# A change to a kernel

A Trainium2 kernel in raw Bass for eight cores. Each change is traced through the code before it is run; then its result is given, and at the end why.

## The inputs

From the reference program:

~~~python
kernel_name = 'mk_seq_postln_d1_jaxref_2048_ff2b0a'
def setup_inputs(seed: int = 0):
    np.random.seed(seed)
    _w = jnp.asarray
    def _L0_attn_setup():
        import jax, jax.numpy as jnp
        import numpy as np
        H = 16
        KVH = 4
        D = 128
        HID = 2048
        EPS = 1e-06
        GROUPS = H // KVH
        def elu_plus_one(x):
            return jax.nn.elu(x) + 1.0
        def _repeat_kv(x, b, s):
            x = x.reshape(b, s, KVH, 1, D)
            x = jnp.broadcast_to(x, (b, s, KVH, GROUPS, D))
            return x.reshape(b, s, H * D)
        def _split_heads(x, b, s, nh):
            return x.reshape(b, s, nh, D).transpose(0, 2, 1, 3)
        key = jax.random.key(seed)
        ks = jax.random.split(key, 8)
        s = 0.02
        return {'hidden_states': jax.random.normal(ks[0], (2, 4096, HID), jnp.float32), 'Wq': jax.random.normal(ks[1], (H * D, HID), jnp.float32) * s, 'bq': jnp.zeros((H * D,), jnp.float32), 'Wk': jax.random.normal(ks[2], (KVH * D, HID), jnp.float32) * s, 'bk': jnp.zeros((KVH * D,), jnp.float32), 'Wv': jax.random.normal(ks[3], (KVH * D, HID), jnp.float32) * s, 'bv': jnp.zeros((KVH * D,), jnp.float32), 'Wo': jax.random.normal(ks[4], (HID, H * D), jnp.float32) * s}
    _L0_attn_in = _L0_attn_setup()
    def _L0_ffn_setup():
        import jax, jax.numpy as jnp
        import numpy as np
        D_MODEL = 2048
        D_FF = 8192
        def absmean_quant(w):
            scale = jnp.mean(jnp.abs(w))
            mask = (jnp.abs(w) >= scale * 0.7).astype(w.dtype)
            return jnp.sign(w) * mask
        key = jax.random.key(seed)
        k_x, k_w1, k_w2 = jax.random.split(key, 3)
        x = jax.random.normal(k_x, (4, 4096, D_MODEL), dtype=jnp.float32)
        w1 = jax.random.normal(k_w1, (D_FF, D_MODEL), dtype=jnp.float32)
        b1 = jnp.zeros((D_FF,), dtype=jnp.float32)
        w2 = jax.random.normal(k_w2, (D_MODEL, D_FF), dtype=jnp.float32)
        b2 = jnp.zeros((D_MODEL,), dtype=jnp.float32)
        return {'x': x, 'w1': w1, 'b1': b1, 'w2': w2, 'b2': b2}
    _L0_ffn_in = _L0_ffn_setup()
    _d = {
        "L0_attn_hidden_states": _L0_attn_in["hidden_states"],
        "L0_attn_Wq": _L0_attn_in["Wq"],
        "L0_attn_bq": _L0_attn_in["bq"],
        "L0_attn_Wk": _L0_attn_in["Wk"],
        "L0_attn_bk": _L0_attn_in["bk"],
        "L0_attn_Wv": _L0_attn_in["Wv"],
        "L0_attn_bv": _L0_attn_in["bv"],
        "L0_attn_Wo": _L0_attn_in["Wo"],
        "L0_ffn_w1": _L0_ffn_in["w1"],
        "L0_ffn_b1": _L0_ffn_in["b1"],
        "L0_ffn_w2": _L0_ffn_in["w2"],
        "L0_ffn_b2": _L0_ffn_in["b2"],
    }
    _x0 = _d["L0_attn_hidden_states"]
    _d["L0_attn_hidden_states"] = jax.random.normal(jax.random.fold_in(jax.random.key(seed), 1), (4, 4096, 2048), dtype=_x0.dtype)
    del _x0
    return _d
~~~

## The kernel

This version passes the check below. Parts that the changes do not touch are left out, as marked.

~~~python
import contextlib
import numpy as np
import concourse.bass as bass
import concourse.mybir as mybir
from concourse.bass_utils import run_bass_kernel_spmd
F32 = mybir.dt.float32
BF16 = mybir.dt.bfloat16
FP8 = mybir.dt.float8e4
AF = mybir.ActivationFunctionType
ALU = mybir.AluOpType
EPS_ATTN = 1e-6
EPS_LN = 1e-5
# ... lines 13 to 15 left out
C07 = float(np.float32(0.7))
KB = 1024
NSC = 32
# ... lines 19 to 51 stand in the diff
ITEMS += [(c, g) for c in range(2, NCH) for g in range(4)]
# ... lines 53 to 64 stand in the diff
    es = contextlib.ExitStack()
    def din(name, shape):
        return nc.dram_tensor(name, shape, F32, kind="ExternalInput").ap()
# ... lines 68 to 73 left out
    w1h = din("w1h", [64, 128, 2048])
# ... lines 75 to 77 left out
    bv = din("bv", [128, 512])
    b1 = din("b1", [128, 64])
# ... lines 80 to 88 stand in the diff
    RW = nc.alloc_sbuf_tensor("RW", [128, 16384], BF16)
    MA = nc.alloc_sbuf_tensor("MA", [128, 4096], F32)
    MB = nc.alloc_sbuf_tensor("MB", [128, 4096], F32)
# ... lines 92 to 98 stand in the diff
    ident = nc.alloc_sbuf_tensor("ident", [128, 128], BF16).ap()
    kvsb = nc.alloc_sbuf_tensor("kvsb", [128, 512], BF16).ap()
# ... lines 101 to 103 left out
    b1_sb = nc.alloc_sbuf_tensor("b1_sb", [128, 64], F32).ap()
# ... lines 105 to 111 left out
    c_eps_ln = nc.alloc_sbuf_tensor("c_eps_ln", [128, 1], F32).ap()
    PBt = [nc.alloc_psum_tensor(f"PB{i}", [128, 512], F32) for i in range(8)]
    PB = [t.ap() for t in PBt]
# ... lines 115 to 119 left out
    def x_quarter(blk, q):
        base = r3 if blk < 4 else r1
# ... lines 122 to 127 left out
    def stage(j):
        return maf[:, j * 2048:(j + 1) * 2048] if j < 2 else mbf[:, 0:2048]
# ... lines 130 to 163 left out
    def wo_sb(ic, g):
        base, o = (rw, 0) if g < 2 else (r1, 0)
        o += ic * 1024 + (g % 2) * 512
        return base[:, o:o + 512]
    def wo_pair(half, pr):
        base, o = (rw, 0) if half == 0 else (r1, 0)
        return base[:, o + pr * 2048: o + (pr + 1) * 2048]
# ... lines 171 to 174 left out
    x1bf = mbb[:, 6144:8192]
    def w1q_sb(k):
        return mc8[:, (k % 4) * 2048:(k % 4 + 1) * 2048]
    def zt(i):
        return mcf[:, 2048 + (i % 2) * 512: 2048 + (i % 2 + 1) * 512]
    def w2q_sb(s, g, q):
# ... lines 181 to 200 stand in the diff
    def st_all(c):
        return stats[:, (c % 8) * 24:(c % 8 + 1) * 24]
    def sem(name):
        return es.enter_context(nc.semaphore(name))
    def sems(name, n):
        return [sem(f"{name}{i}") for i in range(n)]
    d_bq, d_b1, d_bk, d_bv, d_b2 = [sem(n) for n in ("d_bq", "d_b1", "d_bk", "d_bv", "d_b2")]
    d_wk, d_wv, d_x0 = sems("d_wk", 4), sems("d_wv", 4), sems("d_x0_", 4)
    d_x = sems("d_x", 8)
    d_st = sems("d_st", 3)
    d_h = sems("d_h", 3)
# ... lines 212 to 236 stand in the diff
    N_ST = [sum(w_slot(b) == j for b in range(NW_FULL)) for j in range(3)]
    def w_tile(i):
        return w1h[i] if i < 64 else w2h[(i - 64) // 16, (i - 64) % 16]
    def w_half(u):
        return w_tile(NW_FULL + u // 2)[:, (u % 2) * 1024:(u % 2 + 1) * 1024]
# ... lines 242 to 247 left out
    def sync_program(e):
        e.dma_start(out=bk1bc, in_=bk).then_inc(d_bk, 16)
        e.dma_start(out=bvbc, in_=bv).then_inc(d_bv, 16)
# ... lines 251 to 256 stand in the diff
            e.dma_start(out=stage(w_slot(i)), in_=w_tile(i)).then_inc(d_st[w_slot(i)], 16)
        for i in range(NW_ATT):
            load_w(i)
        e.wait_ge(t_q, 61)
        e.dma_start(out=yslot(0), in_=xres[0]).then_inc(d_yi[0], 16)
        e.dma_start(out=yslot(1), in_=xres[1]).then_inc(d_yi[1], 16)
        load_w(NW_ATT)
        load_w(NW_ATT + 1)
# ... lines 265 to 280 stand in the diff
            elif u == 2:
                e.wait_ge(t_tr, 2 * NCH)
# ... lines 283 to 301 stand in the diff
                e.wait_ge(a_abs, NW_ALL)
# ... lines 303 to 337 stand in the diff
        for q in range(4):
            e.dma_start(out=rw[:, q * 2048:(q + 1) * 2048], in_=wkh[q]).then_inc(d_wk[q], 16)
            e.dma_start(out=x_quarter(0, q), in_=xb[0, q]).then_inc(d_x0[q], 16)
        for q in range(4):
            e.dma_start(out=rw[:, 8192 + q * 2048: 8192 + (q + 1) * 2048],
                        in_=wvh[q]).then_inc(d_wv[q], 16)
        e.memset(ident, 1.0).then_inc(p_id)
        e.wait_ge(p_id, 1)
        e.affine_select(ident, ident, pattern=[[-1, 128]], compare_op=ALU.is_equal, fill=0.0,
                        base=0, channel_multiplier=1).then_inc(p_id)
# ... lines 348 to 361 left out
        for pr in range(8):
            if pr % 4 == 0:
                e.wait_ge(t_q, 55 + 3 * (pr // 4))
            e.dma_start(out=wo_pair(1, pr), in_=woh[1, pr]).then_inc(d_wo[1], 16)
        e.wait_ge(d_b2, 16)
        for c in range(NCH):
            e.wait_ge(v_xb, c + 1)
            e.tensor_tensor(yslot(c), yslot(c), b2bc, ALU.add).then_inc(p_b2)
            e.wait_ge(p_b2, c + 1)
            e.dma_start(out=x1s[c], in_=yslot(c)).then_inc(d_x1[c % 3], 16)
# ... lines 372 to 388 stand in the diff
                        in_=w2q_sb(0, g, q)).then_inc(d_w2s[g % 2], 16)
        def store_z(s, g, c):
            i = s * 32 + g * 8 + c
            e.wait_ge(v_z, i + 1)
# ... lines 393 to 428 left out
    def tensor_program(e):
        def kv_products(sc):
            e.wait_ge(v_sk, sc + 1)
            e.wait_ge(v_sv, sc + 1)
            for h in range(4):
                ins = e.matmul(PB[4 + h][:, 0:129], sk_sb(sc)[:, h * 128:(h + 1) * 128],
# ... lines 435 to 437 left out
        for sc in range(NSC):
            blk, cc = sc // 4, sc % 4
# ... lines 440 to 444 left out
            for dc in range(16):
# ... lines 446 to 448 left out
                ins = e.matmul(PB[sc % 2], xs(blk % 4, dc)[:, cc * 128:(cc + 1) * 128], wk_sb(dc),
# ... lines 450 to 455 left out
            for dc in range(16):
                if sc == 0 and dc % 4 == 0:
                    e.wait_ge(d_wv[dc // 4], 16)
                ins = e.matmul(PB[2 + sc % 2], xs(blk % 4, dc)[:, cc * 128:(cc + 1) * 128], wv_sb(dc),
# ... lines 460 to 476 left out
        for n, (ic, t) in enumerate(QORD):
# ... lines 478 to 481 left out
            for dc in range(16):
                ins = e.matmul(PB[n % 3], wq_sb(ic)[:, dc * 128:(dc + 1) * 128], x_own(t, dc),
# ... lines 484 to 487 left out
        def transposes(c):
            e.wait_ge(v_xb, c + 1)
            if c == 0:
                e.wait_ge(a_l, 64)
                e.wait_ge(p_id, 2)
            for half in range(2):
                if c >= 1:
                    e.wait_ge(a_x1T, 2 * c - 1 + half)
                for j in range(8):
                    dc = half * 8 + j
                    ins = e.transpose(PBb[5 + half][:, j * 128:(j + 1) * 128],
                                      x1bf[:, dc * 128:(dc + 1) * 128], ident)
                ins.then_inc(t_tr)
        def threshold(no, bank):
            e.wait_ge(v_thr, N_THR[no] + no + 2)
            e.matmul(PB[bank][:, 0:1], ones, thr[:, 6:7], start=True, stop=True).then_inc(t_thr)
        for i, (c, g) in enumerate(ITEMS):
# ... lines 505 to 509 left out
            else:
                e.wait_ge(v_y, i - 3)
            if i == 4:
                e.wait_ge(d_wo[1], 128)
            if g == 0 and c % 4 == 0:
                e.wait_ge(v_at, QORD.index((15, c // 4)) + 1)
            for ic in range(16):
                ins = e.matmul(PB[WO_BANK[i % 4]], attn_chunk(c, ic), wo_sb(ic, g),
                               start=(ic == 0), stop=(ic == 15))
            ins.then_inc(t_wo)
            if i < 2:
                qkv(62 + i)
# ... lines 522 to 564 stand in the diff
                    for q in range(16):
                        if P == 0:
                            if s == 0:
# ... lines 568 to 589 stand in the diff
            for q in range(16):
                if c == 0 and q % 4 == 0:
# ... lines 592 to 598 stand in the diff
    def vector_program(e):
        e.memset(c_none, -1.0).then_inc(v_init)
# ... lines 601 to 603 left out
        for sc in range(2):
            e.memset(sv_sb(sc), 1.0).then_inc(v_init)
        e.wait_ge(d_bk, 16)
        e.tensor_scalar(bk1bc, bk1bc, 1.0, None, ALU.add).then_inc(v_init)
        e.wait_ge(d_bq, 16)
        e.tensor_scalar(bq1_sb, bq_sb, 1.0, None, ALU.add).then_inc(v_init)
# ... lines 610 to 612 left out
        for sc in range(NSC):
# ... lines 614 to 646 left out
        def make_threshold(no):
            b = N_THR[no] + no
            if no == 0:
                e.wait_ge(a_abs, 64)
                res = wres[:, 0:64]
                e.tensor_scalar(res, wsum[:, 0:64], -K2048, None, ALU.add).then_inc(v_thr)
            else:
                nf = NW_FULL - 64
                res = wres
                e.wait_ge(a_abs, NW_ALL)
                e.tensor_scalar(res[:, 0:nf], wsum[:, 64:NW_FULL], -K2048, None, ALU.add).then_inc(v_thr)
                e.tensor_scalar(res[:, nf:], wsum[:, NW_FULL:], -K2048 / 2, None, ALU.add).then_inc(v_thr)
# ... lines 659 to 665 stand in the diff
            e.wait_ge(v_thr, b + 4)
            e.tensor_scalar(thr[:, 2 * no:2 * no + 1], thr[:, 2 * no + 1:2 * no + 2], -1.0, None,
                            ALU.mult).then_inc(v_thr)
            e.wait_ge(v_thr, b + 5)
        def ternary(dst, src, no, nb, signal):
            if nb >= 1:
                e.wait_ge(*last_tern[0])
            e.tensor_single_scalar(b8t, src, thr[:, 2 * no:2 * no + 1], ALU.is_le,
                                   saturate=False).then_inc(v_b)
            e.wait_ge(v_b, nb + 1)
            e.scalar_tensor_tensor(dst, src, thr[:, 2 * no + 1:2 * no + 2], b8t,
                                   ALU.is_ge, ALU.subtract, saturate=False).then_inc(signal)
# ... lines 678 to 686 stand in the diff
            r = g * 16 + q
            e.wait_ge(d_st[r % 3], w2_load_no(r))
            if g >= 1:
                if q == 0:
                    e.wait_ge(d_w2s[(g - 1) % 2], 256 * ((g - 1) // 2 + 1))
                if q < 15:
# ... lines 693 to 700 stand in the diff
            c, g = ITEMS[j]
            e.wait_ge(v_y, j + 1)
            e.bn_stats(st(c, g), yslot(c)[:, g * 512:(g + 1) * 512]).then_inc(v_bn)
            if j in ENDS:
                e.wait_ge(v_bn, j + 1)
                if c >= 2:
                    e.wait_ge(a_rs, c - 1)
                e.bn_aggr(mv[:, 2 * (c % 2):2 * (c % 2) + 2], st_all(c)).then_inc(v_ag)
        def finish_chunk(c):
            e.wait_ge(a_rs, c + 1)
            e.tensor_scalar(yslot(c), yslot(c), mv[:, 2 * (c % 2):2 * (c % 2) + 1],
                            rstd[:, c % 2:c % 2 + 1], ALU.subtract, ALU.mult).then_inc(v_x1)
# ... lines 713 to 718 left out
        for i, (c, g) in enumerate(ITEMS):
# ... lines 720 to 725 left out
            e.tensor_tensor(y, PB[WO_BANK[i % 4]], y, ALU.add).then_inc(v_y)
# ... lines 727 to 732 left out
            if i == THR1_ITEM - 1:
                make_threshold(0)
            if i in PRE_ITEM:
# ... lines 736 to 746 stand in the diff
            e.wait_ge(t_z, i + 1)
            e.wait_ge(d_zt[i % 2], 16 * (i // 2 + 1))
            e.tensor_tensor(zt(i), PB[F2_BANK[c // 4][c % 4]], zt(i), ALU.add).then_inc(v_z)
            e.wait_ge(v_z, i + 1)
# ... lines 751 to 756 stand in the diff
            tern_w2(0, q)
        for c in range(4):
            evict_z(0, 0, c)
        for g in range(4):
            if g < 3:
                for q in range(12):
                    tern_w2(g + 1, q)
            for c in range(4, 8):
                evict_z(0, g, c)
            if g < 3:
                for q in range(12, 16):
                    tern_w2(g + 1, q)
# ... lines 769 to 771 left out
        e.wait_ge(v_lt, 8)
        e.wait_ge(a_rs2, 1)
        for c in range(8):
# ... lines 775 to 781 stand in the diff
        for c in range(8):
            i = 56 + c
            e.wait_ge(t_z, i + 1)
            e.wait_ge(d_zb[c % 3], 32 * (c // 3 + 1))
            zg = zbuf(c % 3)[:, 1536:2048]
            e.tensor_tensor(zg, PB[F2_BANK[c // 4][c % 4]], zg, ALU.add).then_inc(v_z)
            e.wait_ge(v_z, i + 1)
            e.bn_stats(st(c, 3), zg).then_inc(v_bz)
            e.wait_ge(v_bz, i + 1)
            e.bn_aggr(mv[:, 2 * c:2 * c + 2], st_all(c)).then_inc(v_lt)
            e.wait_ge(v_lt, 8 + c + 1)
# ... lines 793 to 795 left out
    def scalar_program(e):
# ... lines 797 to 800 left out
        def abs_half(u):
            e.wait_ge(d_h[u % 3], 16 * (u // 3 + 1))
            i = NW_FULL + u
            e.activation(stage_half(u), stage_half(u), AF.Abs, accum_out=wsum[:, i:i + 1]).then_inc(a_abs)
        e.wait_ge(v_init, 6)
        for sc in range(NSC):
# ... lines 807 to 835 left out
        def chunk_rstd(c):
# ... lines 837 to 841 left out
            e.activation(lnv[:, c % 2:c % 2 + 1], mv[:, 2 * (c % 2) + 1:2 * (c % 2) + 2], AF.Ln,
                         bias=c_eps_ln).then_inc(a_ls)
# ... lines 844 to 860 left out
        def rstd_all():
            e.wait_ge(v_lt, 8)
            e.wait_ge(v_x1, NCH)
            e.activation(lnv, mv.rearrange("p (c two) -> p c two", two=2)[:, :, 1], AF.Ln,
                         bias=c_eps_ln).then_inc(a_ls2)
            e.wait_ge(a_ls2, 1)
            e.activation(rstd, lnv, AF.Exp, scale=-0.5).then_inc(a_rs2)
        def load_x1r(s, g, c):
            i = s * 32 + g * 8 + c
            if i == 0:
                for j in range(3):
                    e.wait_ge(d_x1[j], 16 * (6 if j == 0 else 5))
                e.wait_ge(v_thr, N_THR[2])
            if i >= 2:
# ... lines 875 to 907 stand in the diff
                            in_=x1s[8 + c, :, 1536:2048]).then_inc(d_zb[c % 3], 16)
        for c in range(8):
            e.wait_ge(v_lt, 8 + c + 1)
            e.wait_ge(v_ln, 8)
            e.activation(lnv[:, c:c + 1], mv[:, 2 * c + 1:2 * c + 2], AF.Ln, bias=c_eps_ln).then_inc(a_ls2)
            e.wait_ge(a_ls2, 2 + c)
            e.activation(rstd[:, c:c + 1], lnv[:, c:c + 1], AF.Exp, scale=-0.5).then_inc(a_rs2)
# ... lines 915 to 929 left out
def kernel(L0_attn_hidden_states, L0_attn_Wq, L0_attn_bq, L0_attn_Wk,
# ... lines 931 to 951 left out
    for c in range(8):
        b, half = c // 2, c % 2
# ... lines 954 to 966 left out
    for c in range(8):
        b, half = c // 2, c % 2
        outp[b, half * 2048:(half + 1) * 2048, :] = res.results[c]["out"]
    return outp
~~~

## The check

Each version is built for the chip and then run in the instruction-level simulator with its race detector on. The run must end, and the outputs must be finite and agree with the reference within bounds. A version can fail by a data race, a semaphore race, a deadlock, NaN or inf, wrong values, a read of memory that it has not written, or a refusal by the build. The simulator fills memory that was never written with NaN and refuses most reads of bytes that still belong to an earlier tile.

## Change 1, to the kernel above

~~~diff
--- before.py
+++ after.py
@@ -19,33 +19,30 @@
 NCH = 16
 NFC = 64
 W_KV0 = 6
-NW_KV = 32
-NW_Q = 40
-NW_WO = 24
+NW_KV = 22
+NW_Q = 32
+NW_WO = 14
 NW_ATT = NW_KV + NW_Q
 NW_FULL = NW_ATT + NW_WO
-NW_ALL = NW_FULL + 2 * (128 - NW_FULL)
-NW_HALF = NW_ALL - NW_FULL
+NW_HALF = 2 * (128 - NW_FULL)
+NW_ALL = NW_FULL + NW_HALF
 NW_COL2 = NW_ALL - 64
+NU = 64
+NU_CL = 4
+THR2_QUAD = 58
 def w_behind_kv(sc):
-    if sc < W_KV0:
-        return range(0)
-    a = sc - W_KV0 + max(0, sc - 26)
-    return range(a, a + (2 if sc >= 26 else 1))
+    a = sc - W_KV0
+    return range(a, a + 1) if 0 <= a < NW_KV else range(0)
 def w_behind_q(n):
-    a = NW_KV + n // 2 + (n + 1) // 8
-    return range(a, NW_KV + (n + 1) // 2 + (n + 2) // 8)
+    return range(NW_KV + n // 2, NW_KV + (n + 1) // 2)
 def w_behind_wo(i):
-    if i < 40:
-        return range(NW_ATT + (i + 1) // 2, NW_ATT + (i + 2) // 2)
-    a = NW_ATT + 20 + (i - 44) // 6
-    return range(a, a + 1) if i in (44, 50, 56, 62) else range(0)
-def w_behind_f(k):
-    return range(min(NW_HALF, 3 * k // 2), min(NW_HALF, 3 * (k + 1) // 2))
+    a = NW_ATT + i // 3
+    return range(a, a + 1) if i % 3 == 0 and i < 3 * NW_WO else range(0)
+def w_behind_u(u):
+    n = THR2_QUAD - 2
+    return range(NW_HALF * min(u, n) // n, NW_HALF * min(u + 1, n) // n)
 def w_slot(i):
-    if i < NW_ATT:
-        return i % 2
-    return (i - NW_ATT) % 3 if i < NW_ATT + 20 else 2
+    return i % 2 if i < NW_ATT else (i - NW_ATT) % 3
 QORD = [(ic, t) for ic in range(13) for t in range(4)]
 QORD += [(ic, t) for t in range(4) for ic in range(13, 16)]
 ITEMS = [(0, 0), (0, 1), (1, 0), (1, 1), (0, 2), (0, 3), (1, 2), (1, 3)]
@@ -53,12 +50,11 @@
 LAST = {c: ITEMS.index((c, 3)) for c in range(NCH)}
 ENDS = {i: c for c, i in LAST.items()}
 WO_BANK = [7, 1, 2, 0]
-F1_BANK = [(3, 4), (1, 2), (7, 0), (5, 6)]
-F2_BANK = [[3, 4, 1, 2], [7, 0, 5, 6]]
-THR1_ITEM = 10
+CL_BANK = [[3, 1, 2, 0], [4, 7, 5, 6], [0, 1, 2, 3], [4, 5, 6, 7]]
+F2_BANK = [[4, 5, 6, 7], [0, 1, 2, 3]]
+THR1_ITEM = 34
 W1_PRE = 4
 PRE_ITEM = [48, 52, 56, 60]
-THR2_STEP = 45
 W2_PRE = 3
 def build_nc():
     nc = bass.Bass("TRN2", target_bir_lowering=False)
@@ -80,9 +76,8 @@
     b2 = din("b2", [128, 2048])
     out = nc.dram_tensor("out", [2048, 2048], F32, kind="ExternalOutput").ap()
     x1s = nc.dram_tensor("x1s", [16, 128, 2048], F32, kind="Internal").ap()
-    x1td = nc.dram_tensor("x1td", [2, 128, 8192], BF16, kind="Internal").ap()
+    hd = nc.dram_tensor("hd", [2, 2, 128, 64 * 512], BF16, kind="Internal").ap()
     zs = nc.dram_tensor("zs", [16, 128, 2048], F32, kind="Internal").ap()
-    w1qd = nc.dram_tensor("w1qd", [64, 128, 2048], FP8, kind="Internal").ap()
     w2qd = nc.dram_tensor("w2qd", [4, 128, 64 * 512], FP8, kind="Internal").ap()
     R1 = nc.alloc_sbuf_tensor("R1", [128, 32768], BF16)
     R3 = nc.alloc_sbuf_tensor("R3", [128, 32768], BF16)
@@ -92,7 +87,7 @@
     MC = nc.alloc_sbuf_tensor("MC", [128, 3072], F32)
     r1, r1f = R1.ap(), R1.bitcast(F32).ap()
     r3, r3f, r38 = R3.ap(), R3.bitcast(F32).ap(), R3.bitcast(FP8).ap()
-    rw = RW.ap()
+    rw, rwf, rw8 = RW.ap(), RW.bitcast(F32).ap(), RW.bitcast(FP8).ap()
     maf, mab = MA.ap(), MA.bitcast(BF16).ap()
     mbf, mbb, mb8 = MB.ap(), MB.bitcast(BF16).ap(), MB.bitcast(FP8).ap()
     mcf, mcb, mc8 = MC.ap(), MC.bitcast(BF16).ap(), MC.bitcast(FP8).ap()
@@ -181,20 +176,39 @@
         if s == 0 and g == 0 and q < W2_PRE:
             return mb8[:, (10 + 2 * q) * KB:(12 + 2 * q) * KB]
         return r38[:, q * 2048:(q + 1) * 2048]
-    def hid(fc):
-        if fc < 16:
-            return rw[:, fc * 1024:(fc + 1) * 1024]
-        if fc < 48:
-            return r1[:, (fc - 16) * 1024:(fc - 15) * 1024]
-        return r3[:, 16384 + (fc - 48) * 1024: 16384 + (fc - 47) * 1024]
-    def x1T(s, t, dc):
-        if s == 0:
-            base, o = r3, t * 8192
-        else:
-            base, o = (mab if t == 0 else mbb), 0
-        return base[:, o + dc * 512: o + (dc + 1) * 512]
-    def zre(c):
-        return r3f[:, (c % 3) * 2048:(c % 3 + 1) * 2048]
+    def w_half_block(fc, hf):
+        return w1q_sb(fc)[:, hf * 1024:(hf + 1) * 1024]
+    def w_sum(j, i):
+        o = (j % 2) * 5120 + i * 1024
+        return rw8[:, o:o + 1024]
+    def xblk(P, hf, th):
+        o = (2 * P + th) * 8192 + hf * 4096
+        return r3[:, o:o + 4096]
+    def xsum(P, i):
+        o = (P * 3 + i) * 4096
+        return r1[:, o:o + 4096]
+    def tq(u, i):
+        o = 2560 + ((u % 2) * 4 + i) * 512
+        return rwf[:, o:o + 512]
+    def hb(P, half, par):
+        base, o = (rw, 13312) if P == 0 else (r1, 30720)
+        o += half * 1024 + par * 512
+        return base[:, o:o + 512]
+    def hb_half(P, half):
+        base, o = (rw, 13312) if P == 0 else (r1, 30720)
+        return base[:, o + half * 1024: o + (half + 1) * 1024]
+    def hid(fc, half):
+        if half == 0:
+            o = (24576 + fc * 512) if fc < 12 else (fc - 12) * 512 if fc < 60 else 30720 + (fc - 60) * 512
+            return r1[:, o:o + 512]
+        if fc < 32:
+            return rw[:, fc * 512:(fc + 1) * 512]
+        return r3[:, 16384 + (fc - 32) * 512: 16384 + (fc - 31) * 512]
+    def hid_rows(a, b, half):
+        base, o = (r1, (24576 + a * 512) if a < 12 else (a - 12) * 512 if a < 60 else 30720) if half == 0 else (
+            (rw, a * 512) if a < 32 else (r3, 16384 + (a - 32) * 512))
+        return base[:, o:o + (b - a) * 512]
+    zre = stage
     zbuf = stage
     def st(c, g):
         return stats[:, (c % 8) * 24 + g * 6:(c % 8) * 24 + (g + 1) * 6]
@@ -212,25 +226,46 @@
     d_wq = sems("d_wq", 3)
     d_wo = sems("d_wo", 2)
     d_yi, d_y, d_x1 = sems("d_yi", 3), sems("d_y", 3), sems("d_x1_", 3)
-    d_w1s, d_w2s = sems("d_w1s", 4), sems("d_w2s", 2)
-    d_sp = sem("d_sp")
-    d_x1t = sems("d_x1t", 2)
+    d_w2s = sems("d_w2s", 2)
+    d_hs = sems("d_hs", 4)
+    d_ha, d_hb = sems("d_ha", 4), sems("d_hb", 4)
     d_zt, d_zs = sems("d_zt", 2), sems("d_zs", 2)
     d_zl, d_o1, d_zb, d_o2 = sems("d_zl", 3), sems("d_o1_", 3), sems("d_zb", 3), sems("d_o2_", 3)
-    d_w1l = sems("d_w1l", 4)
     d_w2l = sems("d_w2l", 4)
-    t_k, t_v, t_kv, t_q, t_n, t_qk, t_wo, t_tr, t_thr, t_h, t_w2, t_z = [
+    t_k, t_v, t_kv, t_q, t_n, t_qk, t_wo, t_tr, t_thr, t_cl, t_m, t_w2, t_z = [
         sem(n) for n in ("t_k", "t_v", "t_kv", "t_q", "t_n", "t_qk", "t_wo", "t_tr", "t_thr",
-                         "t_h", "t_w2", "t_z")]
+                         "t_cl", "t_m", "t_w2", "t_z")]
     (v_init, v_kb, v_sk, v_sv, v_kvev, v_m, v_sq, v_at, v_y, v_bn, v_ag, v_x1, v_xb, v_thr,
-     v_b, v_w1, v_w2, v_z, v_bz, v_ln, v_lt) = [
+     v_b, v_w1, v_w2, v_z, v_bz, v_ln, v_lt, v_bs, v_q) = [
         sem(n) for n in ("v_init", "v_kb", "v_sk", "v_sv", "v_kvev", "v_m", "v_sq", "v_at", "v_y",
                          "v_bn", "v_ag", "v_x1", "v_xb", "v_thr", "v_b", "v_w1", "v_w2", "v_z",
-                         "v_bz", "v_ln", "v_lt")]
-    a_e, a_abs, a_eq, a_l, a_r, a_x1T, a_ls, a_rs, a_h, a_ls2, a_rs2 = [
+                         "v_bz", "v_ln", "v_lt", "v_bs", "v_q")]
+    a_e, a_abs, a_eq, a_l, a_r, a_x1T, a_ls, a_rs, a_h, a_c, a_ls2, a_rs2 = [
         sem(n) for n in ("a_e", "a_abs", "a_eq", "a_l", "a_r", "a_x1T", "a_ls", "a_rs", "a_h",
-                         "a_ls2", "a_rs2")]
-    p_id, p_b2 = sem("p_id"), sem("p_b2")
+                         "a_c", "a_ls2", "a_rs2")]
+    p_id, p_b2, p_bs, p_q, p_c = [sem(n) for n in ("p_id", "p_b2", "p_bs", "p_q", "p_c")]
+    M1, M4, M5, M6, M7, M2, M3 = range(1, 8)
+    def n_m(u, i):
+        return 7 * (u - NU_CL) + i
+    C1, C4, C5 = 1, 2, 3
+    def n_c(u, i):
+        return 3 * (u - NU_CL) + i
+    VD, VG, VH, VF, VC21, VC12 = range(1, 7)
+    def n_q(u, i):
+        return 6 * (u - NU_CL) + i
+    HF, H21, H12, H22 = range(1, 5)
+    def n_h(u, i):
+        return 4 * u + i
+    def n_hs(j):
+        return 16 * (j + 1)
+    Q5, Q1, Q6, Q7, Q2 = range(1, 6)
+    def n_qs(j, i):
+        return 5 * (j - NU_CL // 2) + i
+    def n_pc(u):
+        return 2 * (u - NU_CL) + 2
+    def m_bank(u, i):
+        return (n_m(u, i) - 1) % 8
+    THR2_BANK = m_bank(THR2_QUAD, M7)
     N_THR = [0, 5, 11]
     N_W = [16 * (1 + sum(w_slot(b) == w_slot(i) for b in range(i))) for i in range(NW_FULL)]
     W_PREV = [max([b for b in range(i) if w_slot(b) == w_slot(i)], default=-1) for i in range(NW_FULL)]
@@ -251,6 +286,10 @@
         e.dma_start(out=bq_sb, in_=bq).then_inc(d_bq, 16)
         e.dma_start(out=b1_sb, in_=b1).then_inc(d_b1, 16)
         e.wait_ge(t_k, W_KV0 - 1)
+        def load_hid(P, half, a, b, signal):
+            e.wait_ge(d_hs[2 * P + half], n_hs((b - 1) // 2))
+            e.dma_start(out=hid_rows(a, b, half),
+                        in_=hd[P, half, :, a * 512:b * 512]).then_inc(signal, 16)
         def load_w(i):
             if W_PREV[i] >= 0:
                 e.wait_ge(a_abs, W_PREV[i] + 1)
@@ -265,16 +304,14 @@
         e.wait_ge(t_q, 64)
         e.dma_start(out=yslot(2), in_=xres[2]).then_inc(d_yi[2], 16)
         e.dma_start(out=b2bc, in_=b2).then_inc(d_b2, 16)
-        for i in range(NW_ATT + 2, NW_ATT + 21):
+        for i in range(NW_ATT + 2, NW_FULL):
             load_w(i)
-        for k in range(W1_PRE):
-            if k < 2:
-                e.wait_ge(a_abs, NW_ATT + 19 + k)
+        def load_w1(k):
+            if k >= 2:
+                e.wait_ge(v_w1, k - 1)
             else:
-                e.wait_ge(v_w1, k - 1)
+                e.wait_ge(a_abs, NW_FULL - 1 + k)
             e.dma_start(out=stage(k % 2), in_=w1h[k]).then_inc(d_st[k % 2], 16)
-            if k >= 1:
-                load_w(NW_ATT + 20 + k)
         def load_half(u):
             if u < 2:
                 e.wait_ge(a_abs, NW_FULL)
@@ -283,19 +320,20 @@
             else:
                 e.wait_ge(a_abs, NW_FULL + u - 2)
             e.dma_start(out=stage_half(u), in_=w_half(u)).then_inc(d_h[u % 3], 16)
-        for k in range(W1_PRE, NFC):
-            e.wait_ge(v_w1, k - 1)
-            e.dma_start(out=stage(k % 2), in_=w1h[k]).then_inc(d_st[k % 2], 16)
-            if k == W1_PRE:
-                load_half(0)
-                load_half(1)
-            if k == W1_PRE + 1:
-                load_half(2)
-            if k >= 6:
-                for u in w_behind_f(k - 6):
-                    if u + 3 < NW_HALF:
-                        load_half(u + 3)
-        for r in range(64):
+        for k in range(5):
+            load_w1(k)
+        for h in range(3):
+            load_half(h)
+        for u in range(NU):
+            if 5 + u < NFC and u >= 1:
+                load_w1(4 + u)
+            for h in w_behind_u(u - 1) if u >= 1 else ():
+                if h + 3 < NW_HALF:
+                    load_half(h + 3)
+            if u == 32:
+                load_hid(0, 0, 0, 12, d_ha[0])
+        load_w1(NFC - 1)
+        def load_w2(r):
             if r < 2:
                 e.wait_ge(v_w1, 63 + r)
             elif r == 2:
@@ -303,35 +341,47 @@
             else:
                 e.wait_ge(v_w2, r - 2)
             e.dma_start(out=stage(r % 3), in_=w2h[r // 16, r % 16]).then_inc(d_st[r % 3], 16)
-        for j in range(4):
-            e.wait_ge(d_w1s[j], 16 * 16)
-        e.wait_ge(t_h, 128)
-        for k in range(4):
-            e.dma_start(out=w1q_sb(k), in_=w1qd[k]).then_inc(d_w1l[k % 4], 16)
-        e.wait_ge(v_w2, 64)
-        e.wait_ge(d_sp, 32)
-        e.dma_start(out=mab, in_=x1td[0]).then_inc(d_x1t[0], 16)
-        e.wait_ge(t_z, 4)
-        e.dma_start(out=mbb, in_=x1td[1]).then_inc(d_x1t[1], 16)
-        for k in range(4, NFC):
-            e.wait_ge(t_h, 128 + 2 * (k - 3))
-            e.dma_start(out=w1q_sb(k), in_=w1qd[k]).then_inc(d_w1l[k % 4], 16)
-            if k == 40:
-                e.wait_ge(d_w2s[0], 16 * 32)
-                e.wait_ge(d_w2s[1], 16 * 32)
-                for j in range(3):
-                    e.wait_ge(d_o1[j], 16 * (3 if j < 2 else 2))
-                for u in range(4):
-                    e.dma_start(out=r38[:, u * 8192:(u + 1) * 8192],
-                                in_=w2qd[0, :, u * 8192:(u + 1) * 8192]).then_inc(d_w2l[u], 16)
+        for r in range(3):
+            load_w2(r)
+        e.wait_ge(t_m, n_m(62, M3))
+        load_hid(0, 0, 12, 36, d_ha[1])
+        load_w2(3)
+        e.wait_ge(t_m, n_m(63, M3))
+        load_hid(0, 0, 36, 60, d_ha[2])
+        load_w2(4)
+        e.wait_ge(d_hs[2], n_hs(31))
+        e.wait_ge(d_hs[3], n_hs(31))
+        load_hid(0, 0, 60, 64, d_ha[3])
+        e.wait_ge(v_q, n_q(63, VC12))
+        e.wait_ge(p_c, n_pc(63))
+        e.wait_ge(a_h, n_h(63, H22))
+        e.wait_ge(d_hs[1], n_hs(31))
+        for i in range(4):
+            load_w2(5 + i)
+            load_hid(0, 1, 16 * i, 16 * i + 16, d_hb[i])
+        for r in range(9, 64):
+            load_w2(r)
+        e.wait_ge(t_z, 28)
+        load_hid(1, 0, 0, 12, d_ha[0])
+        load_hid(1, 0, 12, 36, d_ha[1])
+        load_hid(1, 0, 36, 60, d_ha[2])
+        load_hid(1, 0, 60, 64, d_ha[3])
+        def reload_w2(g, qt):
+            if qt < 3:
+                e.wait_ge(t_w2, 15 * (3 + g) + 4 * (qt + 1))
+            else:
+                e.wait_ge(t_z, 8 * (4 + g))
+            e.dma_start(out=r38[:, qt * 8192:(qt + 1) * 8192],
+                        in_=w2qd[g, :, qt * 8192:(qt + 1) * 8192]).then_inc(d_w2l[qt], 16)
+        e.wait_ge(d_w2s[0], 16 * 32)
+        e.wait_ge(d_w2s[1], 16 * 32)
+        for qt in range(4):
+            reload_w2(0, qt)
+        for i in range(4):
+            load_hid(1, 1, 16 * i, 16 * i + 16, d_hb[i])
         for g in range(1, 4):
-            for u in range(4):
-                if u < 3:
-                    e.wait_ge(t_w2, 45 + 15 * (g - 1) + 4 * (u + 1))
-                else:
-                    e.wait_ge(t_z, 32 + 8 * g)
-                e.dma_start(out=r38[:, u * 8192:(u + 1) * 8192],
-                            in_=w2qd[g, :, u * 8192:(u + 1) * 8192]).then_inc(d_w2l[u], 16)
+            for qt in range(4):
+                reload_w2(g, qt)
         for j in range(3):
             e.wait_ge(d_o2[j], 16 * (3 if j < 2 else 2))
     def gpsimd_program(e):
@@ -372,17 +422,41 @@
             if c + 3 < NCH:
                 e.wait_ge(d_x1[c % 3], 16 * (c // 3 + 1))
                 e.dma_start(out=yslot(c + 3), in_=xres[c + 3]).then_inc(d_y[c % 3], 16)
-            if c == 13:
-                for k in range(W1_PRE):
-                    e.wait_ge(v_w1, k + 1)
-                    e.dma_start(out=w1qd[k], in_=w1q_sb(k)).then_inc(d_w1s[k % 4], 16)
-                e.wait_ge(a_x1T, 24)
-                e.dma_start(out=x1td[0], in_=r3[:, 16384:24576]).then_inc(d_sp, 16)
+            if c == 14:
+                e.wait_ge(t_wo, 64)
+                e.tensor_tensor(xsum(0, 1), xblk(0, 0, 0), xblk(0, 0, 1), ALU.add).then_inc(p_bs)
         e.wait_ge(a_x1T, 32)
-        e.dma_start(out=x1td[1], in_=r3[:, 24576:32768]).then_inc(d_sp, 16)
-        for k in range(W1_PRE, NFC):
-            e.wait_ge(v_w1, k + 1)
-            e.dma_start(out=w1qd[k], in_=w1q_sb(k)).then_inc(d_w1s[k % 4], 16)
+        e.wait_ge(d_x1[0], 16 * 6)
+        e.tensor_tensor(xsum(1, 1), xblk(1, 0, 0), xblk(1, 0, 1), ALU.add).then_inc(p_bs)
+        def sum_block(j, i):
+            a11, a12 = w_half_block(2 * j, 0), w_half_block(2 * j, 1)
+            a21, a22 = w_half_block(2 * j + 1, 0), w_half_block(2 * j + 1, 1)
+            if i == Q5:
+                e.wait_ge(v_w1, 2 * j + 1)
+                if j >= 4:
+                    e.wait_ge(t_m, n_m(2 * (j - 2) + 1, M3))
+                e.tensor_tensor(w_sum(j, 0), a11, a12, ALU.add, saturate=False).then_inc(p_q)
+            else:
+                if i == Q1:
+                    e.wait_ge(v_w1, 2 * j + 2)
+                x, y, op, k = {Q1: (a11, a22, ALU.add, 1), Q6: (a21, a11, ALU.subtract, 2),
+                               Q7: (a12, a22, ALU.subtract, 3), Q2: (a21, a22, ALU.add, 4)}[i]
+                e.tensor_tensor(w_sum(j, k), x, y, op, saturate=False).then_inc(p_q)
+        def last_sums(u):
+            e.wait_ge(v_q, n_q(u, VC12))
+            e.tensor_tensor(tq(u, 3), tq(u, 3), tq(u, 2), ALU.add).then_inc(p_c)
+            e.wait_ge(p_c, n_pc(u) - 1)
+            e.tensor_tensor(tq(u, 3), tq(u, 3), tq(u, 1), ALU.subtract).then_inc(p_c)
+        for i in (Q5, Q1, Q6, Q7, Q2):
+            sum_block(2, i)
+        for u in range(NU_CL, NU):
+            j, P = u // 2, u % 2
+            if u > NU_CL:
+                last_sums(u - 1)
+            if j + 1 < 32:
+                for i in (Q5,) if P == 0 else (Q1, Q6, Q7, Q2):
+                    sum_block(j + 1, i)
+        last_sums(NU - 1)
         def store_w2(g, q):
             e.wait_ge(v_w2, g * 16 + q + 1)
             e.dma_start(out=w2qd[g, :, q * 2048:(q + 1) * 2048],
@@ -522,43 +596,82 @@
             if i - 4 in ENDS:
                 transposes(ENDS[i - 4])
             if i == THR1_ITEM:
-                e.wait_ge(v_at, 64)
                 threshold(0, 4)
+        for u in range(NU_CL):
+            j, P = u // 2, u % 2
+            e.wait_ge(v_w1, 2 * j + 2)
+            for o, (th, par) in enumerate(((0, 0), (0, 1), (1, 0), (1, 1))):
+                if u == 0:
+                    e.wait_ge(v_y, (60, 62, 63, 64)[o])
+                    e.wait_ge(a_x1T, 16)
+                if u == 1:
+                    if o == 0:
+                        e.wait_ge(v_thr, N_THR[1])
+                        e.wait_ge(a_x1T, 24)
+                    if o == 2:
+                        e.wait_ge(a_x1T, 32)
+                if u >= 2:
+                    e.wait_ge(a_h, 4 * (u - 2) + 4)
+                for dc in range(16):
+                    ins = e.matmul(PB[CL_BANK[u][o]], w1q_sb(2 * j + par)[:, dc * 128:(dc + 1) * 128],
+                                   xblk(P, dc // 8, th)[:, (dc % 8) * 512:(dc % 8 + 1) * 512],
+                                   start=(dc == 0), stop=(dc == 15))
+                ins.then_inc(t_cl)
+                if u == 0 and o == 2:
+                    transposes(15)
+        def product(u, i, w, x):
+            for dc in range(8):
+                ins = e.matmul(PB[m_bank(u, i)], w[:, dc * 128:(dc + 1) * 128], x[:, dc * 512:(dc + 1) * 512],
+                               start=(dc == 0), stop=(dc == 7))
+            ins.then_inc(t_m)
+        for u in range(NU_CL, NU):
+            j, P = u // 2, u % 2
+            first = u == NU_CL
+            if u == THR2_QUAD:
+                e.wait_ge(v_q, n_q(u - 1, VH))
+                threshold(1, THR2_BANK)
+            if P == 0:
+                e.wait_ge(p_q, n_qs(j, Q1))
+            if u < NU_CL + 2:
+                e.wait_ge(v_bs, 2 * P + 2)
+            if first:
+                e.wait_ge(a_h, 12)
+            elif u >= NU_CL + 2:
+                e.wait_ge(v_q, n_q(u - 2, VC12))
+            product(u, M1, w_sum(j, 1), xsum(P, 0))
+            if u < NU_CL + 2:
+                e.wait_ge(v_bs, 4 + 2 * P + 2)
+            if not first:
+                e.wait_ge(a_c, n_c(u - 1, C1))
+            product(u, M4, w_half_block(2 * j + 1, 1), xblk(P, 1, 0))
+            if not first:
+                e.wait_ge(a_c, n_c(u - 1, C4))
+            product(u, M5, w_sum(j, 0), xblk(P, 1, 1))
+            if P == 0:
+                e.wait_ge(p_q, n_qs(j, Q6))
+            if u < NU_CL + 2:
+                e.wait_ge(p_bs, P + 1)
+            if not first:
+                e.wait_ge(a_c, n_c(u - 1, C5))
+            product(u, M6, w_sum(j, 2), xsum(P, 1))
+            if P == 0:
+                e.wait_ge(p_q, n_qs(j, Q7))
+            if u == THR2_QUAD:
+                e.wait_ge(v_thr, N_THR[2])
+            if first:
+                e.wait_ge(a_h, 16)
+            else:
+                e.wait_ge(v_q, n_q(u - 1, VH))
+            product(u, M7, w_sum(j, 3), xsum(P, 2))
+            if P == 0:
+                e.wait_ge(p_q, n_qs(j, Q2))
+            if not first:
+                e.wait_ge(v_q, n_q(u - 1, VF))
+            product(u, M2, w_sum(j, 4), xblk(P, 0, 0))
+            if not first:
+                e.wait_ge(v_q, n_q(u - 1, VC21))
+            product(u, M3, w_half_block(2 * j, 0), xblk(P, 0, 1))
         for s in range(2):
-            for k in range(NFC):
-                if s == 0:
-                    if k == 1:
-                        e.wait_ge(v_y, 64)
-                    if k >= 4:
-                        e.wait_ge(a_h, 2 * (k - 4) + 2)
-                    if k == 0:
-                        e.wait_ge(v_thr, N_THR[1])
-                        e.wait_ge(a_x1T, 16)
-                    if k == 2:
-                        transposes(15)
-                    if k == 3:
-                        e.wait_ge(a_x1T, 32)
-                    if k == THR2_STEP:
-                        e.wait_ge(a_h, 2 * (THR2_STEP - 2) + 2)
-                        threshold(1, F1_BANK[(THR2_STEP - 2) % 4][0])
-                    if k == THR2_STEP + 2:
-                        e.wait_ge(v_thr, N_THR[2])
-                    e.wait_ge(v_w1, k + 1)
-                else:
-                    if k == 0:
-                        e.wait_ge(v_z, 28)
-                        e.wait_ge(d_x1t[0], 16)
-                        e.wait_ge(d_x1t[1], 16)
-                    if k == 2:
-                        e.wait_ge(v_z, 32)
-                    if k >= 4:
-                        e.wait_ge(a_h, 128 + 2 * (k - 4) + 2)
-                    e.wait_ge(d_w1l[k % 4], 16 * (k // 4 + 1))
-                for t in range(2):
-                    for dc in range(16):
-                        ins = e.matmul(PB[F1_BANK[k % 4][t]], w1q_sb(k)[:, dc * 128:(dc + 1) * 128],
-                                       x1T(s, t, dc), start=(dc == 0), stop=(dc == 15))
-                    ins.then_inc(t_h)
             for g in range(4 if s == 0 else 3):
                 for P in range(2):
                     p = s * 8 + 2 * g + P
@@ -568,22 +681,27 @@
                                 e.wait_ge(v_w2, g * 16 + q + 1)
                             elif q % 4 == 0:
                                 e.wait_ge(d_w2l[q // 4], 16 * (g + 1))
-                        if g == 0 and q == 0:
-                            e.wait_ge(a_h, s * 128 + (124 if P == 0 else 128))
-                        if g == 0 and P == 0 and q == 15:
-                            e.wait_ge(a_h, s * 128 + 128)
+                        if g == 0 and P == 0 and q in (0, 3, 9, 15):
+                            e.wait_ge(d_ha[(0, 3, 9, 15).index(q)], 16 * (s + 1))
+                        if g == 0 and P == 1 and q % 4 == 0:
+                            e.wait_ge(d_hb[q // 4], 16 * (s + 1))
                         for j in range(4):
                             fc = 4 * q + j
                             for cc in range(4):
-                                if q == 0 and j == 0 and g >= 1:
-                                    e.wait_ge(v_z, 4 * (p - 2) + cc + 1)
-                                c = P * 4 + cc
-                                ins = e.matmul(PB[F2_BANK[P][cc]], hid(fc)[:, c * 128:(c + 1) * 128],
+                                if fc == 0:
+                                    if p >= 2:
+                                        e.wait_ge(v_z, 4 * (p - 2) + cc + 1)
+                                    elif p == 0:
+                                        e.wait_ge(v_q, n_q(62, VC12))
+                                        e.wait_ge(a_c, n_c(63, C5))
+                                    elif cc == 0:
+                                        e.wait_ge(v_q, n_q(63, VC12))
+                                ins = e.matmul(PB[F2_BANK[P][cc]], hid(fc, P)[:, cc * 128:(cc + 1) * 128],
                                                w2q_sb(s, g, q)[:, j * 512:(j + 1) * 512],
                                                start=(fc == 0), stop=(fc == 63))
                                 if fc == 63:
                                     ins.then_inc(t_z)
-                        if P == 1 and q < 15 and g < 3:
+                        if P == 1 and q < 15:
                             ins.then_inc(t_w2)
         for c in range(8):
             e.wait_ge(v_z, 48 + c + 1)
@@ -592,7 +710,8 @@
                     e.wait_ge(d_w2l[q // 4], 16 * 4)
                 for j in range(4):
                     fc = 4 * q + j
-                    ins = e.matmul(PB[F2_BANK[c // 4][c % 4]], hid(fc)[:, c * 128:(c + 1) * 128],
+                    ins = e.matmul(PB[F2_BANK[c // 4][c % 4]],
+                                   hid(fc, c // 4)[:, (c % 4) * 128:(c % 4 + 1) * 128],
                                    w2q_sb(1, 3, q)[:, j * 512:(j + 1) * 512],
                                    start=(fc == 0), stop=(fc == 63))
             ins.then_inc(t_z)
@@ -659,7 +778,7 @@
             e.wait_ge(v_thr, b + 1)
             e.reduce_sum(thr[:, 6:7], res, mybir.AxisListType.X).then_inc(v_thr)
             e.wait_ge(t_thr, no + 1)
-            bank = 4 if no == 0 else F1_BANK[(THR2_STEP - 2) % 4][0]
+            bank = 4 if no == 0 else THR2_BANK
             e.tensor_scalar(thr[:, 4:5], PB[bank][:, 0:1], C24, CBAR, ALU.mult, ALU.add).then_inc(v_thr)
             e.wait_ge(v_thr, b + 3)
             e.tensor_scalar(thr[:, 2 * no + 1:2 * no + 2], thr[:, 4:5], C07, None, ALU.mult).then_inc(v_thr)
@@ -678,9 +797,10 @@
         last_tern = [None]
         def tern_w1(k):
             e.wait_ge(d_st[k % 2], w1_load_no(k))
-            if k >= 4:
-                e.wait_ge(t_h, 2 * (k - 4) + 2)
-                e.wait_ge(d_w1s[k % 4], 16 * (k // 4))
+            if 4 <= k < 8:
+                e.wait_ge(t_cl, 8 * (k // 2 - 1))
+            elif k >= 8:
+                e.wait_ge(t_m, n_m(2 * (k // 2 - 2) + 1, M3))
             ternary(w1q_sb(k), stage(k % 2), 0, k, v_w1)
             last_tern[0] = (v_w1, k + 1)
         def tern_w2(g, q):
@@ -693,8 +813,10 @@
                     e.wait_ge(t_w2, 15 * (g - 1) + q + 1)
                 else:
                     e.wait_ge(t_z, 8 * g)
+            elif q == 0:
+                e.wait_ge(a_abs, NW_ALL)
             elif q == W2_PRE:
-                e.wait_ge(t_h, 128)
+                e.wait_ge(t_m, n_m(62, M3))
             ternary(w2q_sb(0, g, q), stage(r % 3), 1, 64 + r, v_w2)
             last_tern[0] = (v_w2, r + 1)
         def bn_item(j):
@@ -736,11 +858,50 @@
                 tern_w1(PRE_ITEM.index(i))
         bn_item(63)
         finish_chunk(15)
-        for k in range(W1_PRE, NFC):
-            tern_w1(k)
-            if k - W1_PRE == THR2_STEP - 1:
+        e.wait_ge(a_x1T, 16)
+        e.tensor_tensor(xsum(0, 0), xblk(0, 0, 0), xblk(0, 1, 1), ALU.add).then_inc(v_bs)
+        e.tensor_tensor(xsum(0, 2), xblk(0, 1, 0), xblk(0, 1, 1), ALU.add).then_inc(v_bs)
+        e.wait_ge(a_x1T, 32)
+        e.tensor_tensor(xsum(1, 0), xblk(1, 0, 0), xblk(1, 1, 1), ALU.add).then_inc(v_bs)
+        e.wait_ge(d_x1[1], 16 * 5)
+        e.tensor_tensor(xsum(1, 2), xblk(1, 1, 0), xblk(1, 1, 1), ALU.add).then_inc(v_bs)
+        tern_w1(4)
+        tern_w1(5)
+        e.wait_ge(v_bs, 4)
+        for P in range(2):
+            e.wait_ge(t_cl, 12 + 4 * P)
+            e.wait_ge(p_bs, P + 1)
+            e.tensor_tensor(xblk(P, 0, 1), xblk(P, 0, 1), xblk(P, 1, 1), ALU.subtract).then_inc(v_bs)
+            e.tensor_tensor(xblk(P, 1, 0), xblk(P, 1, 0), xblk(P, 0, 0), ALU.subtract).then_inc(v_bs)
+        def sum_c12(u):
+            e.wait_ge(t_m, n_m(u, M3))
+            e.tensor_tensor(tq(u, 2), PB[m_bank(u, M3)], tq(u, 2), ALU.add).then_inc(v_q)
+        for u in range(NU_CL, NU):
+            j, P = u // 2, u % 2
+            if u > NU_CL:
+                sum_c12(u - 1)
+            if u == THR2_QUAD:
                 make_threshold(1)
-        for q in range(W2_PRE):
+            if j + 1 < 32:
+                tern_w1(2 * (j + 1) + P)
+            elif u == NU - 1:
+                tern_w2(0, 0)
+            e.wait_ge(a_c, n_c(u, C5))
+            if u >= NU_CL + 2:
+                e.wait_ge(a_h, n_h(u - 2, H22))
+            e.tensor_tensor(tq(u, 3), tq(u, 1), tq(u, 2), ALU.subtract).then_inc(v_q)
+            e.wait_ge(v_q, n_q(u, VD))
+            e.tensor_tensor(tq(u, 0), tq(u, 0), tq(u, 3), ALU.add).then_inc(v_q)
+            e.wait_ge(t_m, n_m(u, M6))
+            e.wait_ge(v_q, n_q(u, VG))
+            e.tensor_tensor(tq(u, 3), PB[m_bank(u, M6)], tq(u, 0), ALU.add).then_inc(v_q)
+            e.wait_ge(t_m, n_m(u, M7))
+            e.wait_ge(v_q, n_q(u, VH))
+            e.tensor_tensor(tq(u, 0), PB[m_bank(u, M7)], tq(u, 0), ALU.add).then_inc(v_q)
+            e.wait_ge(t_m, n_m(u, M2))
+            e.tensor_tensor(tq(u, 1), PB[m_bank(u, M2)], tq(u, 1), ALU.add).then_inc(v_q)
+        sum_c12(NU - 1)
+        for q in range(1, W2_PRE):
             tern_w2(0, q)
         def evict_z(s, g, c):
             i = s * 32 + g * 8 + c
@@ -751,6 +912,7 @@
             e.bn_stats(st(c, g), zt(i)).then_inc(v_bz)
         def aggregate(s):
             e.wait_ge(v_bz, 32 * (s + 1))
+            e.wait_ge(a_rs, NCH)
             for c in range(8):
                 e.bn_aggr(mv[:, 2 * c:2 * c + 2], st_all(c)).then_inc(v_lt)
         for q in range(W2_PRE, 16):
@@ -775,7 +937,6 @@
             e.wait_ge(d_zl[c % 3], 16 * (c // 3 + 1))
             e.tensor_scalar(zre(c), zre(c), mv[:, 2 * c:2 * c + 1], rstd[:, c:c + 1],
                             ALU.subtract, ALU.mult).then_inc(v_ln)
-        e.wait_ge(v_ln, 8)
         for g in range(3):
             for c in range(8):
                 evict_z(1, g, c)
@@ -875,33 +1036,79 @@
                 e.wait_ge(d_zs[i % 2], n_zst(i - 2))
                 e.wait_ge(v_bz, i - 1)
             e.dma_start(out=zt(i), in_=x1s[s * 8 + c, :, g * 512:(g + 1) * 512]).then_inc(d_zt[i % 2], 16)
+        def store_hid(u, half):
+            j, P = u // 2, u % 2
+            e.wait_ge(a_h, n_h(u, H21 if half == 0 else H22))
+            e.dma_start(out=hd[P, half, :, 2 * j * 512:(2 * j + 2) * 512],
+                        in_=hb_half(P, half)).then_inc(d_hs[2 * P + half], 16)
+        def gelu(u, half, par, src):
+            j, P = u // 2, u % 2
+            if j == 0 and P == 1:
+                e.wait_ge(p_b2, NCH)
+            if j >= 1 and par == 0:
+                e.wait_ge(d_hs[2 * P + half], n_hs(j - 1))
+            e.activation(hb(P, half, par), src, AF.Gelu,
+                         bias=b1_sb[:, 2 * j + par:2 * j + par + 1]).then_inc(a_h)
         e.wait_ge(d_b1, 16)
-        for s in range(2):
-            for k in range(NFC):
-                for t in range(2):
-                    e.wait_ge(t_h, s * 128 + 2 * k + t + 1)
-                    if s == 0 and k == 16 and t == 0:
-                        for j in range(3):
-                            e.wait_ge(d_x1[j], 16 * (6 if j == 0 else 5))
-                    if s == 0 and k == 48 and t == 0:
-                        e.wait_ge(d_sp, 32)
-                    e.activation(hid(k)[:, t * 512:(t + 1) * 512], PB[F1_BANK[k % 4][t]], AF.Gelu,
-                                 bias=b1_sb[:, k:k + 1]).then_inc(a_h)
-                if s == 0 and k == 2:
+        for u in range(NU_CL):
+            for o, (th, par) in enumerate(((0, 0), (0, 1), (1, 0), (1, 1))):
+                e.wait_ge(t_cl, 4 * u + o + 1)
+                gelu(u, th, par, PB[CL_BANK[u][o]])
+                if o % 2 == 1:
+                    store_hid(u, th)
+                if u == 0 and o == 2:
                     evict_x1T(15)
-                if s == 0:
-                    for u in w_behind_f(k):
-                        abs_half(u)
-                if s == 1 and k == 3:
-                    rstd_all()
-            for g in range(4 if s == 0 else 3):
-                for c in range(8):
-                    load_x1r(s, g, c)
+            for h in w_behind_u(u):
+                abs_half(h)
+        def copy_product(u, i, k, slot):
+            e.wait_ge(t_m, n_m(u, i))
+            if u >= NU_CL + 2 and k != C1:
+                e.wait_ge(p_c, n_pc(u - 2))
+            if u >= NU_CL + 2:
+                e.wait_ge(a_h, n_h(u - 2, H22))
+            e.activation(tq(u, slot), PB[m_bank(u, i)], AF.Copy).then_inc(a_c)
+        for u in range(NU_CL, NU):
+            halves = list(w_behind_u(u))
+            if u > NU_CL:
+                e.wait_ge(v_q, n_q(u - 1, VC12))
+                gelu(u - 1, 1, 0, tq(u - 1, 2))
+            copy_product(u, M1, C1, 0)
+            if u > NU_CL:
+                store_hid(u - 1, 0)
+            for h in halves[:1]:
+                abs_half(h)
+            copy_product(u, M4, C4, 1)
+            copy_product(u, M5, C5, 2)
+            if u > NU_CL:
+                e.wait_ge(p_c, n_pc(u - 1))
+                gelu(u - 1, 1, 1, tq(u - 1, 3))
+            for h in halves[1:]:
+                abs_half(h)
+            if u > NU_CL:
+                store_hid(u - 1, 1)
+            e.wait_ge(v_q, n_q(u, VF))
+            gelu(u, 0, 0, tq(u, 0))
+            e.wait_ge(v_q, n_q(u, VC21))
+            gelu(u, 0, 1, tq(u, 1))
+        store_hid(NU - 1, 0)
+        e.wait_ge(v_q, n_q(NU - 1, VC12))
+        gelu(NU - 1, 1, 0, tq(NU - 1, 2))
+        e.wait_ge(p_c, n_pc(NU - 1))
+        gelu(NU - 1, 1, 1, tq(NU - 1, 3))
+        store_hid(NU - 1, 1)
+        for g in range(4):
+            for c in range(8):
+                load_x1r(0, g, c)
+        rstd_all()
+        for g in range(3):
+            for c in range(8):
+                load_x1r(1, g, c)
         for c in range(8):
             if c == 0:
-                e.wait_ge(t_h, 256)
                 e.wait_ge(d_zs[0], 16 * 28)
                 e.wait_ge(d_zs[1], 16 * 28)
+                for j in range(3):
+                    e.wait_ge(d_o1[j], 16 * (3 if j < 2 else 2))
             if c < 3:
                 e.dma_start(out=zbuf(c % 3)[:, 0:1536], in_=zs[8 + c, :, 0:1536]).then_inc(d_zb[c % 3], 16)
                 e.dma_start(out=zbuf(c % 3)[:, 1536:2048],
~~~

### Trace

1. The hunks, in diff order.
- Constants: NW_KV=22, NW_Q=32, NW_WO=14, so NW_ATT=54, NW_FULL=68, NW_HALF=120, NW_ALL=188. New schedules and banks.
- DRAM: `hd` replaces `x1td` and `w1qd`.
- Views: `rwf`, `rw8`, `w_sum`, `xblk`, `xsum`, `tq`, `hb`, a new `hid`, and `zre = stage`.
- Semaphores: d_hs, d_ha, d_hb, t_cl, t_m, v_bs, v_q, a_c, p_bs, p_q, p_c. Gone are d_w1s, d_sp, d_x1t, d_w1l, t_h.
- Sync: new loads of w1, halves, w2 and `load_hid`.
- GpSimd: x sums, weight sums, `last_sums`.
- Tensor: 4 classic units, then 60 units of seven products; second layer with new `hid`.
- Vector: x sums, combinations, threshold bank.
- Scalar: gelu into `hb`, stores to `hd`, product copies. The block at k == 16 that waited on all of d_x1 is removed.

2. Algebra. The products are M1=(a11+a22)(B11+B22), M2=(a21+a22)B11, M3=a11(B12-B22), M4=a22(B21-B11), M5=(a11+a12)B22, M6=(a21-a11)(B11+B12), M7=(a12-a22)(B21+B22). Vector forms tq3=M4-M5, tq0=M1+M4-M5, tq3=M6+tq0, tq0+=M7 (C11), tq1=M2+M4 (C21), tq2=M3+M5 (C12). GpSimd forms tq3+tq2-tq1 = M1-M2+M3+M6, which is C22. The gelu targets match (half, par). Weight sums lie in -2..2, exact in FP8.

3. PSUM banks. The bank is (n_m-1)%8, so each product reuses the bank from eight products earlier. M1 follows M3 of u-2 and waits `n_q(u - 2, VC12)`. M4, M5 and M6 follow M1, M4 and M5 of u-1 and wait C1, C4 and C5. M7, M2 and M3 follow M6, M7 and M2 and wait VH, VF and VC21. At u=4, M1 to M6 use banks 0 to 3, covered by `a_h, 12`; M7 uses bank 4, covered by `a_h, 16`. The threshold at u=58 has n=383, bank 6, last read by VH of u=57, which is waited. For u=0 the banks 1, 2, 0 wait v_y 62, 63, 64. Closed.

4. The removed `e.wait_ge(v_at, 64)` at THR1_ITEM=34. Could bank 4 still be read? `threshold` waits v_thr 2, which Vector raises after item 33. Where the visible query work ends (qkv 62 and 63 at items 0 and 1), Vector's matching lines are left out, but they likely precede item 33 in its stream. No fault is shown.

5. Weight slots. `tern_w1(6)` waits t_cl 16; `tern_w1(8)` waits n_m(5,M3)=14. PE reaches M3 of that unit only after `n_qs(j, Q2)` for its j, so GpSimd has read the slot. `w_sum` j=4 also waits 14. In RW, `w_sum` ends at byte 10240, tq spans 10240 to 26624, and `hb(0)` starts at bf16 13312, byte 26624. No overlap.

6. Progress. Sync at u waits v_w1 3+u, given by Vector's tern_w1(u+2) in iteration u. That tile was loaded two iterations earlier. Halves finish at u=55, before the threshold at 58. ACT's last gelus for u-1 need VC12 and p_c of u-1, both reached before unit u blocks. `transposes(15)` follows u=0, o=2, and ACT evicts after t_cl 3. No cycle.

7. `xblk` updates. `t_cl, 12` covers readers u=0 and 2, and 16 covers u=1 and 3. `v_bs, 4` and `p_bs, P + 1` cover the sums. Products wait 2P+2 and 4+2P+2. For `xsum(0,1)` GpSimd waits t_wo 64; PE had issued transposes(13) at item 59 behind a_x1T 26, so chunks 0 to 7 are evicted. Closed.

8. What occupies R1 before the new writers? Own x block t fills r1 at t*8192. Wo half 1 enters 0..16383 after t_q 55 and 58. `yslot(0)` and `yslot(1)` load after t_q 61 (block 2, 16384..24575). `yslot(2)` and b2bc load after t_q 64, when block 3, 24576..32767, is free. Each is 4096 bf16 units. The definitions are left out, but the guards agree: `xsum(1,1)` at 16384 waits d_x1[0] 96, `xsum(1,2)` at 20480 waits d_x1[1] 80, and `hb(1)` at 30720 waits p_b2 16. That places yslot(2) at 24576..28671 and b2bc above it.

9. Who still reads yslot(2)? Chunk 14: `e.dma_start(out=x1s[c], in_=yslot(c)).then_inc(d_x1[c % 3], 16)` raises d_x1[2] to 80 (chunks 2, 5, 8, 11, 14). GpSimd's reload wait runs only for c+3 < 16, so its last d_x1[2] wait is at c=11, for 64.

10. Who writes there next? At sync u == 32, `load_hid(0, 0, 0, 12, d_ha[0])` writes r1[24576:30720]. Its own wait is d_hs[0] >= n_hs(5)=96, the store of unit 10. Does that imply d_x1[2] >= 80? The chain runs through gelu, products, p_bs 2 and v_bs. It contains p_b2 16, d_x1[0] 96 (chunk 15) and d_x1[1] 80 (chunk 13). p_b2 orders GpSimd's add, not the DMA after it. d_x1[0] belongs to chunk 15's transfer, issued after chunk 14's. The Trainium skill's DMA page states that completion is not FIFO per issuing engine and that only a transfer's full semaphore count means that all its data has landed. So nothing in the printed chain orders chunk 14's read before this write.

11. Does another wait cover it? The old ACT block at k == 16 waited for all three d_x1; it is removed. The same waits remain only in `load_x1r` at i == 0, after unit 63's store. Sync does not depend on that at u=32. Left-out evict and finish lines could hold such a wait, but none is printed. In time the store is long finished; the ordering is still missing.

12. Other `hid` loads. Rows 12..36 wait unit 62's M3 and rows 36..60 wait unit 63's, which frees xsum(0) and xsum(1). Rows 60..64 wait d_hs[2] and d_hs[3]. Half 1 waits VC12, p_c, a_h and d_hs[1]. The second pass waits t_z 28, and t_z 32 through `reload_w2(0, 3)`. All are closed.

13. Weighing. Algebra, banks, weight slots and progress hold. The fault found is a write-after-read between two DMAs on R1 24576..28671: the store of x1 chunk 14 and the first hidden reload, with d_x1[2] at 80 awaited by nobody before it. A detector that works by ordering reports it on any schedule; only an unseen wait, or treating the GpSimd queue as FIFO, would hide it. The forecast is a data race.

Verdict before the run: it fails with a data race (chance of passing: 36 in 100).

### Result

The version failed with a data race.

~~~text
RaceCondition: Single-core race (core 0)
WRITE(MB) without proper synchronization with prior op WRITE(MB) which is DVE instruction #1190, but this WRITE is only synchronized with DVE instructions through #1188. The current op is SDMA packets on SWDGE queue 0 (qPoolDynamic) engines 0,1,2,3,4,5,6,7,8,9,10,11,12,13,14,15 (#201 on engine 0).
Prior Instruction I-4851 : DVE TensorScalarPtr out=[dt.float32@MB_set:[[4096, 128], [1, 2048]]] in=[dt.float32@MB_set:[[4096, 128], [1, 2048]], dt.float32@mv_set+4:[[16, 128], [1, 1]], dt.float32@rstd_set+2:[[8, 128], [1, 1]]] op0=AluOpType.subtract reverse0=False op1=AluOpType.mult reverse1=False apply_transpose=False is_tensor_scalar_addr=False is_scalar_tensor_tensor=False is_tensor_tensor_scan=False negate_second_output=False  update:S[v_ln]++1
Current Instruction I-1636 :  PL DMACopy out=[dt.float32@MB_set:[[4096, 128], [1, 2048]]] in=[dt.float32@zs_set+786432:[[2048, 128], [1, 2048]]] queue=qPoolDynamic mode=Copy oob_is_err=True cce_op=AluOpType.bypass single_packet=False ant_dge_precooked=False  update:S[d_zl0]+=16
~~~

## Trying a fix

The Pool DMA reads `zs_set+786432`, chunk 3 at 262144 elements each, and raises `d_zl0`, but writes MB. The earlier DVE write, #1190, uses `mv_set+4` and `rstd_set+2`, so it normalises chunk 2 there. The load is ordered only through DVE #1188, likely chunk 0. The old `zre` reduced its argument by `c % 3`; the diff's `zre = stage` drops that, and `stage(j)` sends every j from 2 upward to `mbf[:, 0:2048]`. Chunk 3 thus lands on chunk 2 instead of chunk 0's slot in MA. A repair can restore three-slot rotation within the new buffers. Wrapping `zre` serves every caller, left-out ones included. Printed `zbuf` calls already pass `c % 3`, and `load_w2` passes `r % 3`, so they need no change.

~~~diff
--- before.py
+++ after.py
@@ -209,5 +209,6 @@
             (rw, a * 512) if a < 32 else (r3, 16384 + (a - 32) * 512))
         return base[:, o:o + (b - a) * 512]
-    zre = stage
+    def zre(c):
+        return stage(c % 3)
     zbuf = stage
     def st(c, g):
~~~

Chunk 3 now reuses MA's first slot, whose previous user is chunk 0, matching `d_zl[c % 3]` and the existing slot waits. Chunks 6 and 7 rotate likewise, and the final `zbuf` loads wait on all three `d_o1` totals of 3, 3 and 2 stores. No space is added. The remaining risk is a second-pass ordering or a value error that the stopped run never reached; the printed counts and the product algebra make that less likely than a pass. Chance of passing: 85 in 100.

The patched version passed the check.

The run confirms that the race is gone and that nothing behind it fails this check; the patched version was not run on a chip. The patch cures the fault: chunks 3 and 6 return to the first slot and chunks 4 and 7 to the second, while chunk 5 keeps the third slot, where `stage(5)` had put it already. It adds no wait and keeps the slots in the stage buffers, so it gives up no part of the change. That the slot waits fit was a guess at left-out lines, which the pass supports. No other place to mend shows.

## Why change 1 failed

The rule comes from the code and the message: a slot's guard must order the new write after the last use of the same bytes. The semaphores rotate over three slots and `zre` is called with unreduced chunk numbers, so a view that wraps at three as well fits these waits. Before the change, the `c % 3` inside the old view did that. With `return stage(c % 3)` a wait on chunk 0 is again the right guard for chunk 3. A chip would be harmed too (not run): DMA and VectorE are unsynchronised without a semaphore, so chunk 3's load can overwrite chunk 2 while it is normalised or stored.

The trace in hindsight. The forecast of a data race was right, but it was reached by a wrong cause: steps 9 to 11 chose chunk 14's store in R1, while the race is in MB through `zre`. Step 1 listed `zre = stage`, and no later step tested it with c in `range(8)`.

Step 10, "nothing in the printed chain orders chunk 14's read before this write", is false. The chain holds d_x1[0] at 96, the full count with chunk 15's later store. By the Trainium skill's DMA page all 16 engines post on SWDGE, and when a later descriptor on the same queue of an engine completes, an earlier one has finished reading.

Step 11, "the ordering is still missing", and step 13, "The fault found" and "reports it on any schedule", fall with it. The patched version keeps those lines and passes. Steps 4 and 8 rested on left-out lines.

To carry over. When a rotating buffer view is replaced by an alias of another helper, evaluate the helper at every index its callers pass, here 0 to 7, and check that the waits before each reuse cover the last use of the same bytes; where the semaphores rotate over a modulus, the simplest way is a view that wraps at the same modulus.
